# A change to a kernel

A Trainium2 kernel in Tile for eight cores. Each change is traced through the code before it is run; then its result is given, and at the end why.

## The inputs

From the reference program:

~~~python
kernel_name = 'mk_decoder_postln_d1_seqx_r8_a50914'
~~~

The reference program's inputs, by name, type and shape, before any split over the cores:

~~~text
x: bfloat16 [32, 128, 128]
ctx_1024: bfloat16 [32, 128, 128]
L0_attn_W_q: bfloat16 [128, 128]
L0_attn_W_k: bfloat16 [128, 128]
L0_attn_W_v: bfloat16 [128, 128]
L0_attn_W_o: bfloat16 [128, 128]
L0_attn_W_down_kv: bfloat16 [128, 32]
L0_attn_W_up_k: bfloat16 [32, 128]
L0_attn_W_up_v: bfloat16 [32, 128]
L0_xattn_Wv: bfloat16 [128, 128]
L0_xattn_bv: bfloat16 [128]
L0_xattn_Wo: bfloat16 [128, 128]
L0_xattn_bo: bfloat16 [128]
L0_ffn_ln_g: bfloat16 [128]
L0_ffn_ln_b: bfloat16 [128]
L0_ffn_router_w: bfloat16 [128, 8]
L0_ffn_eg: bfloat16 [8, 128]
L0_ffn_eb: bfloat16 [8, 128]
L0_ffn_W1: bfloat16 [8, 128, 512]
L0_ffn_b1: bfloat16 [8, 512]
L0_ffn_W2: bfloat16 [8, 128, 512]
L0_ffn_b2: bfloat16 [8, 512]
L0_ffn_Wo: bfloat16 [8, 512, 128]
L0_ffn_bo: bfloat16 [8, 128]
~~~

## The kernel

This version passes the check below. Parts that the changes do not touch are left out, as marked.

~~~python
import contextlib
import numpy as np
from concourse import mybir, bass, dve_ops
F32 = mybir.dt.float32
BF = mybir.dt.bfloat16
FH = mybir.dt.float16
I32 = mybir.dt.int32
U32 = mybir.dt.uint32
ALU = mybir.AluOpType
AF = mybir.ActivationFunctionType
AX = mybir.AxisListType
ET = mybir.EngineType
NOVT = 4
NOVB = 2 * NOVT
W0, W1_, W2_, W3_, W4, W5, W6, W7, W8, W9, W10 = (0, 0, 0, 0, 0, 0, 0, 0, 0, 0, 0)
def input_shard_spec():
    m = ("core_a", "core_b", "hbm")
    return {"x": (m, None, None), "ctx_1024": (m, None, None)}
def _pack(parts):
    off, cols, o = {}, [], 0
    for n, a in parts:
        a = np.asarray(a)
        full = np.zeros((128, a.shape[1]), a.dtype)
        full[: a.shape[0]] = a
        off[n] = (o, o + a.shape[1])
        cols.append(full)
        o += a.shape[1]
    return off, np.ascontiguousarray(np.concatenate(cols, axis=1))
# ... lines 29 to 77 left out
def kernel(tc, ins, outs):
    nc = tc.nc
    A = lambda n: ins["L0_attn_" + n]
    X = lambda n: ins["L0_xattn_" + n]
# ... lines 82 to 84 left out
    V = nc.vector
    PO = nc.gpsimd
    tt, ts, stt = V.tensor_tensor, V.tensor_scalar, V.scalar_tensor_tensor
    act = nc.scalar.activation
    SC = float(1.0 / np.sqrt(128.0))
    def mmx(out, lhsT, rhs, start, stop, **k):
        mm(out, lhsT=lhsT, rhs=rhs, start=start, stop=stop, skip_group_check=True, **k)
    def bc(ap, shape):
        return ap.to_broadcast(shape)
    def row(ap):
        return ap.rearrange("p (o t) -> p o t", o=1)
    with tc.sbuf_pool(name="sb", bufs=1) as P1, tc.sbuf_pool(name="sb2", bufs=3) as P2, contextlib.ExitStack() as ctx_stack:
        def sb(shape, dt, name):
            return P1.tile(shape, dt, name=name)
        def rot(shape, dt, name):
            return P2.tile(shape, dt, name=name)
# ... lines 101 to 110 left out
        def K(n, r0=0, r1=128):
            t, a, b = ctab[n]
            return t[r0:r1, a:b]
# ... lines 114 to 124 left out
        PO.affine_select(out=identh[:], in_=onesm[:], pattern=[[-1, 128]], compare_op=ALU.is_equal, fill=0.0, base=0, channel_multiplier=1)
        S, C, G_ = nc.sync.dma_start, nc.scalar.dma_start, PO.dma_start
# ... lines 127 to 170 left out
        PO_ = ctx_stack.enter_context(tc.psum_pool(name="po", bufs=1))
        PM = ctx_stack.enter_context(tc.psum_pool(name="pm", bufs=1))
        ps_stack = ctx_stack.enter_context(contextlib.ExitStack())
        PP = ps_stack.enter_context(tc.psum_pool(name="ps", bufs=1))
        def psum(shape, dt=F32):
            return PM.tile(shape, dt, name="m", bufs=3)
        late = []
        def sbank(k):
            return late[0].tile([128, 512], F32, name="x", bufs=4) if late else PP.tile([128, 512], F32, name=f"s{k}", bufs=2)
        with tc.manual_schedule():
            def warm(n, dst, start=False, w=None):
                w = w or dst.shape[-1]
                for _ in range(n):
                    mmx(dst[:, 0:w], wt[:, 0:128], wt[:, 0:w], start, False)
# ... lines 185 to 187 left out
            ST = sb([128, 256], BF, "ST")
# ... lines 189 to 196 left out
            MT = sb([64, 128], FH, "MT")
            V.tensor_copy(out=MT[:], in_=mt_ps[:])
            tt(out=MT[32:64, :], in0=mt_ps[32:64, :], in1=MT[32:64, :], op=ALU.subtract)
            xT = sb([128, 512], BF, "xT")
            act(out=xT[:], in_=xT_ps[:], func=AF.Copy)
            ak_ps = psum([128, 128])
# ... lines 203 to 214 left out
            for bh in range(2):
                sl = slice(256 * bh, 256 * bh + 256)
                act(out=kT[:, sl], in_=k_ps[bh][:, 0:256], func=AF.Copy)
                for j in range(4):
                    (V if bh == 0 else PO).tensor_scalar(out=km[:, j, sl], in0=kT[:, sl], scalar1=K("mask")[:, j:j + 1], scalar2=None, op0=ALU.mult)
                if bh == 0:
                    act(out=qx[:, :, :, 0, :], in_=qv, func=AF.Copy)
# ... lines 222 to 226 left out
            wx_ps = PO_.tile([128, 4, 128], F32, name="o", bufs=1)
# ... lines 228 to 232 left out
            vv = v_ps[:].rearrange("p b (h d) -> p b h d", h=16)
            act(out=vx[:, :, :, 0, 0:8], in_=vv, func=AF.Copy, scale=K("mAB")[:, 0:1])
            act(out=WoX[:], in_=wx_ps[:], func=AF.Copy)
            x1 = sb([128, 4, 128], F32, "x1"); x1h = sb([128, 4, 128], FH, "x1h")
            bl = sb([128, 4, 8, 2, 1], F32, "bl")
            mv1 = sb([128, 4, 2], F32, "mv1"); lv1 = sb([128, 4], F32, "lv1"); rs1 = sb([128, 4], F32, "rs1"); nm1 = sb([128, 4], F32, "nm1")
            def score_ops(n, k):
                bp, g = units[n]
                s2 = sbank(k)
                ops = []
                for j in range(4):
                    for b in range(2):
                        for h in range(2):
                            bb = 2 * bp + b
                            ops.append((s2[64 * h:64 * h + 64, :].rearrange("p (b j t) -> p b j t", b=2, j=4)[:, b, j, :],
                                        km[32 * g:32 * g + 32, j, bb * 128 + 64 * h:bb * 128 + 64 * h + 64],
                                        qx[32 * g:32 * g + 32, bb, h, k, :], j == 0 and b == 0, j == 3 and b == 1, (32 * g, 64 * h)))
                return s2, ops
            def scores(a, b):
                sa, oa = score_ops(a, 1) if a is not None and a < 8 else (None, [])
                sb_, ob_ = score_ops(b, 0) if b < 8 else (None, [])
                seq = []
                for i in range(8):
# ... lines 256 to 262 left out
                if oa:
                    pr = P2.tile([128, 2, 2, 4, 64], FH, name="pr", bufs=4)
                    act(out=pr[:, 1].rearrange("p b j t -> p (b j t)"), in_=sa[:], func=AF.Exp, scale=K("scol"))
                    act(out=pr[:, 0].rearrange("p b j t -> p (b j t)"), in_=sds[a][:], func=AF.Exp, scale=SC)
                    prs[a] = pr
            sds, prs = {}, {}
            units = [(bp, g) for bp in range(2) for g in range(4)]
            def pv(bp, g, pr, o_ps):
                for b in range(2):
                    for jj in range(2):
                        pair = 2 * g + jj
                        for k in range(2):
                            for hp in range(2):
                                oo = o_ps[64 * hp:64 * hp + 64, b, pair]
                                mmx(oo if k == 0 else oo[:, ::-1, :], pr[:, k, b, 2 * jj + hp, :],
                                    vx[:, 2 * bp + b, 2 * pair + hp].rearrange("p a c -> p (a c)"),
                                    g == 0 and b == 0 and jj == 0 and k == 0, g == 3 and b == 1 and jj == 1 and k == 1, tile_position=(0, 64 * hp))
            z1t, oTt, ont = {}, {}, {}
            def fin_a(bp, o_ps):
                bs = slice(2 * bp, 2 * bp + 2)
                o_v = o_ps[:, 0:288].rearrange("p (b a h d) -> p b a h d", b=2, a=8, h=2)
                V.reciprocal(out=bl[:, bs], in_=o_v[:, :, :, :, 8:9])
                on = rot([128, 32, 8], FH, "on")
                tt(out=on[:], in0=o_v.rearrange("p b a h d -> p (b a h) d")[:, :, 0:8], in1=bc(bl[:, bs].rearrange("p b a h o -> p (b a h) o"), [128, 32, 8]), op=ALU.mult)
                ont[bp] = on
            def fin_z(bp, za, zb):
                z1t[bp] = [za[:, 0:128], zb[:, 0:128] if zb is not None else za[:, 128:256]]
                for b in range(2):
                    mmx(z1t[bp][b], xT[:, (2 * bp + b) * 128:(2 * bp + b + 1) * 128], ident, b == 0 or zb is not None, False)
            def fin_b(bp):
                on = ont[bp]
                oT_ps = psum([128, 2, 128], FH)
                for b in range(2):
                    nc.tensor.transpose(oT_ps[:, b, :], on[:, 16 * b:16 * b + 16].rearrange("p a b -> p (a b)"), ident)
                oT = rot([128, 2, 128], FH, "oT")
                if bp == 0:
                    V.tensor_copy(out=oT[:], in_=oT_ps[:])
                else:
                    act(out=oT[:], in_=oT_ps[:], func=AF.Copy)
                oTt[bp] = oT
            def fin_c(bp):
                z1, oT = z1t[bp], oTt[bp]
                bs = slice(2 * bp, 2 * bp + 2)
                for b in range(2):
                    for hp in range(2):
                        for half in range(2):
                            mmx(z1[b][64 * half:64 * half + 64, :], oT[:, b, 64 * hp:64 * hp + 64], WoX[:, 2 * half + hp, :], False, hp == 1, tile_position=(0, 64 * half))
            def fin_s(bp):
                z1 = z1t[bp]
                bs = slice(2 * bp, 2 * bp + 2)
                s6 = [rot([128, 6], F32, f"bnst{b}") for b in range(2)]
                for b in range(2):
                    V.bn_stats(out=s6[b][:], in_=z1[b])
                for b in range(2):
                    V.bn_aggr(out=mv1[:, 2 * bp + b, :], in_=s6[b][:])
                act(out=lv1[:, bs], in_=mv1[:, bs, 1], func=AF.Ln, bias=epst[:, 0:1])
                act(out=rs1[:, bs], in_=lv1[:, bs], func=AF.Exp, scale=-0.5)
            def fin_d(bp):
                z1 = z1t[bp]
                bs = slice(2 * bp, 2 * bp + 2)
                b0 = 2 * bp
                stt(out=nm1[:, bs], in0=mv1[:, bs, 0], scalar=-1.0, in1=rs1[:, bs], op0=ALU.mult, op1=ALU.mult)
                def on_v(dst, b):
                    ts(out=dst[:, b0 + b, :], in0=z1[b], scalar1=mv1[:, b0 + b, 0:1], scalar2=rs1[:, b0 + b:b0 + b + 1], op0=ALU.subtract, op1=ALU.mult)
                def on_a(dst, b):
                    act(out=dst[:, b0 + b, :], in_=z1[b], func=AF.Identity, scale=rs1[:, b0 + b:b0 + b + 1], bias=nm1[:, b0 + b:b0 + b + 1])
                on = on_v if bp else on_a
                on(x1h, 0)
                on(x1h, 1)
                fx[bp] = on_a
            fx = {}
            def fin_x(bp):
                fx[bp](x1, 0)
                fx[bp](x1, 1)
# ... lines 337 to 339 left out
            def xat_a(bp):
                b0 = 2 * bp
                g_ps = psum([128, 2, 32])
                for b in range(2):
                    for g in range(4):
                        mmx(g_ps[32 * g:32 * g + 32, b, :], x1h[:, b0 + b, 32 * g:32 * g + 32], ct[:, b0 + b, 32 * g:32 * g + 32], b == 0, b == 1, tile_position=(0, 32 * g))
                gps[bp] = g_ps
            gps = {}
            def xat_g(bp):
                b0 = 2 * bp
                g_ps = gps[bp]
                bs = slice(b0, b0 + 2)
                stt(out=gm[:, bs, :], in0=g_ps[:], scalar=SC, in1=bc(row(K("neg")), [128, 2, 32]), op0=ALU.mult, op1=ALU.add)
                V.tensor_reduce(out=nmx[:, bs], in_=gm[:, bs, :], axis=AX.X, op=ALU.max, negate=True)
            def xat_e(bp):
                b0 = 2 * bp
                for b in range(b0, b0 + 2):
                    act(out=pe[:, b, :], in_=gm[:, b, :], func=AF.Exp, bias=nmx[:, b:b + 1], accum_out=sm[:, b:b + 1])
            def xat_b(bp):
                b0 = 2 * bp
                bs = slice(b0, b0 + 2)
                V.reciprocal(out=rsm[:, bs, 0], in_=sm[:, bs])
                tt(out=bd[:, bs, :], in0=pe[:, bs, :], in1=bc(rsm[:, bs], [128, 2, 32]), op=ALU.mult)
                o1_ps = psum([128, 256])
                for b in range(2):
                    for g in range(4):
                        mmx(o1_ps[32 * g:32 * g + 32, b * 128:(b + 1) * 128], bd[32 * g:32 * g + 32, b0 + b, :],
                            vpT[32 * g:32 * g + 32, (b0 + b) * 128:(b0 + b + 1) * 128], b == 0, b == 1, tile_position=(32 * g, 32 * g))
                o1t[bp] = o1_ps
            o1t = {}
            def xat_c(bp):
                V.tensor_copy(out=o1[:, 256 * bp:256 * bp + 256], in_=o1t[bp][:])
            colf = sb([128, 3], F32, "colf"); rwf = sb([128, 8], F32, "rwf"); GCr = sb([128, 136], F32, "GCr"); rl = sb([128, 8], FH, "rl")
            PO.tensor_copy(out=colf[:], in_=cols[:])
            PO.tensor_copy(out=rwf[:], in_=rw[:])
            PO.tensor_scalar(out=GCr[:, 128:136], in0=rwf[:], scalar1=colf[:, 1:2], scalar2=None, op0=ALU.mult)
            PO.tensor_scalar(out=GCr[:, 0:128], in0=K("cent"), scalar1=colf[:, 1:2], scalar2=None, op0=ALU.mult)
            wT = sb([128, 2, 128], BF, "wT"); cT = sb([128, 512], BF, "cT"); vpT = sb([128, 512], FH, "vpT")
            GC = sb([128, 264], FH, "GC"); brow = sb([128, 8], F32, "brow"); egT = sb([128, 6, 8], F32, "egT"); B2x = sb([128, 8, 4, 128], BF, "B2x")
            rh = GC[:, 128:136]
            gcp = []
            def prep(n):
# ... lines 382 to 390 left out
                if n == 2:
                    vp_ps = psum([128, 512])
                    mmx(vp_ps[:], wT[:, 0, :], cT[:], True, True)
                    ts(out=vpT[:], in0=vp_ps[:], scalar1=colf[:, 0:1], scalar2=None, op0=ALU.add)
                if n == 3:
                    gc_ps = psum([128, 272])
# ... lines 397 to 412 left out
                if n in (4, 5):
                    for e in range(4 * (n - 4), 4 * (n - 4) + 4):
                        PO.tensor_copy(out=B2x[:, e], in_=bc(egT[:, 2:6, e:e + 1], [128, 4, 128]))
            scores(None, 0)
            scores(0, 1)
            ts(out=vx[:, :, :, 1, 0:8], in0=vv, scalar1=K("mAB")[:, 1:2], scalar2=None, op0=ALU.mult)
            scores(1, 2)
            z2s = sb([128, 4, 128], F32, "z2s")
            mv2 = sb([128, 4, 2], F32, "mv2"); lv2 = sb([128, 2, 4], F32, "lv2"); rs3 = sb([128, 4], F32, "rs3"); rs2 = sb([128, 4], F32, "rs2")
            sd3 = sb([128, 4], F32, "sd3"); eq3 = sb([128, 4], F32, "eq3")
            nTh = sb([128, 512], FH, "nTh"); nTl = sb([128, 512], FH, "nTl"); dg = sb([128, 4, 128], FH, "dg")
            vs = sb([128, 4], F32, "vs"); junk = sb([128, 4, 128], FH, "junk"); vt = sb([128, 4], F32, "vt")
            x2 = sb([128, 4, 128], F32, "x2")
            m8 = sb([128, 4, 8], F32, "m8"); i8 = sb([128, 4, 8], U32, "i8"); lg = sb([128, 4, 8], F32, "lg")
            z2, xct, nTt, lgt = {}, {}, {}, {}
            def z_in(bp):
                z2[bp] = sbank(bp) if bp else sbank(0)
                mmx(z2[bp][:, 0:256], K("row0"), bc(row(bor[:]), [128, 2, 128]), True, False)
            def z_a(bp):
                for b in range(2):
                    mmx(z2[bp][:, b * 128:b * 128 + 128], o1[:, (2 * bp + b) * 128:(2 * bp + b + 1) * 128], wT[:, 1, :], False, b == 1)
            def z_e(bp):
                tt(out=z2s[:, 2 * bp:2 * bp + 2, :], in0=z2[bp][:, 0:256].rearrange("p (b d) -> p b d", b=2), in1=x1[:, 2 * bp:2 * bp + 2, :], op=ALU.add)
            def z_t(bp):
                nT_ps = psum([128, 256])
                for b in range(2):
                    nc.tensor.transpose(nT_ps[:, b * 128:(b + 1) * 128], z2s[:, 2 * bp + b, :], K("identf"))
                nTt[bp] = nT_ps
            def z_s(bp):
                s6 = [rot([128, 6], F32, f"bnst{b}") for b in range(2)]
                for b in range(2):
                    V.bn_stats(out=s6[b][:], in_=z2s[:, 2 * bp + b, :])
                for b in range(2):
                    V.bn_aggr(out=mv2[:, 2 * bp + b, :], in_=s6[b][:])
            def z_b(bp):
                sl = slice(256 * bp, 256 * bp + 256)
                bs = slice(2 * bp, 2 * bp + 2)
                act(out=nTh[:, sl], in_=nTt[bp][:], func=AF.Copy)
                tt(out=nTl[:, sl], in0=nTt[bp][:], in1=nTh[:, sl], op=ALU.subtract)
                act(out=lv2[:, 0, bs], in_=mv2[:, bs, 1], func=AF.Ln, bias=epst[:, 1:2], scale=1.0 + 1e-5)
                act(out=sd3[:, bs], in_=lv2[:, 0, bs], func=AF.Exp, scale=0.5)
                act(out=rs3[:, bs], in_=lv2[:, 0, bs], func=AF.Exp, scale=-0.5)
                for b in range(2 * bp, 2 * bp + 2):
                    act(out=dg[:, b, :], in_=ident, func=AF.Copy, scale=sd3[:, b:b + 1])
            def z_x2(bp):
                bs = slice(2 * bp, 2 * bp + 2)
                act(out=lv2[:, 1, bs], in_=mv2[:, bs, 1], func=AF.Ln, bias=epst[:, 0:1])
                act(out=rs2[:, bs], in_=lv2[:, 1, bs], func=AF.Exp, scale=-0.5)
                PO.tensor_scalar(out=eq3[:, bs], in0=mv2[:, bs, 1], scalar1=1e-5, scalar2=1e-10, op0=ALU.mult, op1=ALU.add)
                for b in range(2 * bp, 2 * bp + 2):
                    PO.tensor_scalar(out=x2[:, b, :], in0=z2s[:, b, :], scalar1=mv2[:, b, 0:1], scalar2=rs2[:, b:b + 1], op0=ALU.subtract, op1=ALU.mult)
            def z_b2(bp):
                lg_ps = psum([128, 2, 8])
                lgt[bp] = lg_ps
                xct[bp] = sbank(bp)
                xc_ps = xct[bp][:, 0:256].rearrange("p (b d) -> p b d", b=2)
                for b in range(2):
                    nh = nTh[:, (2 * bp + b) * 128:(2 * bp + b + 1) * 128]
                    mmx(lg_ps[:, b, :], nh, rh, b == 0, False)
                    mmx(lg_ps[:, b, :], nh, rl[:], False, False)
                    mmx(xc_ps[:, b, :], nh, GC[:, 0:128], b == 0, False)
                for b in range(2):
                    mmx(lg_ps[:, b, :], nTl[:, (2 * bp + b) * 128:(2 * bp + b + 1) * 128], rh, False, b == 1)
            def z_b3(bp):
                xc_ps = xct[bp][:, 0:256].rearrange("p (b d) -> p b d", b=2)
                for b in range(2):
                    mmx(xc_ps[:, b, :], dg[:, 2 * bp + b, :], GC[:, 136:264], False, b == 1)
            def z_c(bp):
                xc_ps = xct[bp][:, 0:256].rearrange("p (b d) -> p b d", b=2)
                for b in range(2 * bp, 2 * bp + 2):
                    act(out=junk[:, b, :], in_=xc_ps[:, b % 2, :], func=AF.Square, accum_out=vs[:, b:b + 1])
            def z_r(bp):
                for b in range(2):
                    bb = 2 * bp + b
                    stt(out=lg[:, bb, :], in0=lgt[bp][:, b, :], scalar=rs3[:, bb:bb + 1], in1=brow[:], op0=ALU.mult, op1=ALU.add)
                for b in range(2 * bp, 2 * bp + 2):
                    V.max(out=m8[:, b, :], in_=lg[:, b, :])
                for b in range(2 * bp, 2 * bp + 2):
                    V.max_index(out=i8[:, b, :], in_max=m8[:, b, :], in_values=lg[:, b, :])
            def acc_init(bp, js=range(4)):
                for j in js:
                    for b in (2 * bp, 2 * bp + 1):
                        mmx(acc[32 * b:32 * b + 32, j, :], K("identf")[:, j::4], x2[:, b, :], j == 0, False, tile_position=(0, 32 * b))
            for n in range(8):
# ... lines 497 to 499 left out
                if g == 0:
                    o_ps = sbank(0) if bp else PO_.tile([128, 512], F32, name="o", bufs=1)
# ... lines 502 to 513 left out
                if n == 4:
                    scores(7, 8)
                    fin_z(0, PO_.tile([128, 512], F32, name="o", bufs=1), None)
# ... lines 517 to 549 left out
            z_b(0)
            z_x2(0)
            z_b2(0)
            z_t(1)
            z_s(1)
            z_b3(0)
            z_r(0)
            z_b(1)
            z_c(0)
            z_b2(1)
            z_b3(1)
            acc = PO_.tile([128, 4, 128], F32, name="o", bufs=1)
            acc_init(0, (0, 1))
            z_r(1)
            z_c(1)
            dl = sb([128, 4], F32, "dl"); ex = sb([128, 4], F32, "ex")
            idf = sb([128, 4, 2], F32, "idf")
            oh = sb([128, 4, 2, 8], FH, "oh")
            def top2():
                V.tensor_copy(out=idf[:], in_=i8[:, :, 0:2])
                tt(out=dl[:], in0=m8[:, :, 1], in1=m8[:, :, 0], op=ALU.subtract)
                tt(out=oh[:].rearrange("p a b c -> p (a b) c"), in0=bc(row(K("iota8")), [128, 8, 8]),
                   in1=bc(idf[:].rearrange("p a (b o) -> p (a b) o", o=1), [128, 8, 8]), op=ALU.is_equal)
            def top2b():
                act(out=ex[:], in_=dl[:], func=AF.Exp)
            top2()
            top2b()
            z_x2(1)
            M = sb([128, 4, 8], FH, "M")
            tt(out=M[:], in0=oh[:, :, 0, :], in1=oh[:, :, 1, :], op=ALU.add)
            R_b = psum([128, 512])
            R_ps = R_b[:, 0:40].rearrange("p (a b) -> p a b", b=8)
            mmx(R_ps[:, 0:4, :].rearrange("p j e -> p (j e)"), K("tri"), M[:].rearrange("p j e -> p (j e)"), True, False)
            for j in range(3):
                mmx(R_ps[:, j + 1:4, :], K("ones"), bc(M[:, j:j + 1, :], [128, 3 - j, 8]), False, False)
            V.tensor_copy(out=Mp[:, :, 0:8], in_=M[:])
            for j in range(4):
                mmx(R_ps[:, 4, 0:1], Mp[:, j], K("ones")[:, 0:1], False, j == 3)
            acc_init(0, (2, 3))
            warm(7, sbank(0), True, 128)
            e1 = sb([128, 4], F32, "e1"); g12 = sb([128, 4, 2], F32, "g12"); r4 = sb([128, 4], F32, "r4")
            lv4 = sb([128, 4], F32, "lv4"); dum = sb([128, 4], F32, "dum")
            xh = sb([128, 4, 128], BF, "xh")
            g12h = sb([128, 4, 2], FH, "g12h")
            ge = sb([128, 4, 2, 8], FH, "ge"); gate = sb([128, 4, 8], FH, "gate")
            def gates_lead():
                stt(out=vt[:], in0=vs[:], scalar=1.0 / 128, in1=eq3[:], op0=ALU.mult, op1=ALU.add)
                act(out=lv4[:], in_=vt[:], func=AF.Ln)
                act(out=r4[:], in_=lv4[:], func=AF.Exp, scale=-0.5)
                act(out=dum[:, 0:1], in_=r4[:, 3:4], func=AF.Silu)
            def scale_x():
                for bp in range(2):
                    tt(out=xh[:, 2 * bp:2 * bp + 2, :], in0=xct[bp][:, 0:256].rearrange("p (b d) -> p b d", b=2), in1=bc(r4[:, 2 * bp:2 * bp + 2].rearrange("p (b o) -> p b o", o=1), [128, 2, 128]), op=ALU.mult)
            def gates_mid():
                ts(out=e1[:], in0=ex[:], scalar1=1.0, scalar2=None, op0=ALU.add)
                V.reciprocal(out=g12[:, :, 0], in_=e1[:])
                tt(out=g12[:, :, 1], in0=g12[:, :, 0], in1=ex[:], op=ALU.mult)
            def gates_tail():
                tt(out=ge[:].rearrange("p a b c -> p (a b) c"), in0=oh[:].rearrange("p a b c -> p (a b) c"),
                   in1=bc(g12[:].rearrange("p a (b o) -> p (a b) o", o=1), [128, 8, 8]), op=ALU.mult)
                V.tensor_copy(out=g12h[:], in_=g12[:])
                tt(out=gate[:], in0=ge[:, :, 0, :], in1=ge[:, :, 1, :], op=ALU.add)
            gates_lead()
            R = sb([128, 4, 8], F32, "R")
            sv = sb([128, 4, 8], F32, "sv")
            stt(out=sv[:], in0=R_ps[:, 0:4, :], scalar=1.0, in1=M[:], op0=ALU.add, op1=ALU.mult)
            cnt = sb([128, 1], F32, "cnt")
            V.tensor_copy(out=cnt[:], in_=R_ps[:, 4, 0:1])
            V.tensor_copy(out=R[:], in_=R_ps[:, 0:4, :])
            Pst = sb([128, 8, 4, 128], FH, "Pst")
            def build_p(e, eng):
                for j in range(4):
                    eng.tensor_scalar(out=Pst[:, e, j, :], in0=K("iota"), scalar1=sv[:, j, e:e + 1], scalar2=None, op0=ALU.is_equal)
            nb6 = sb([128, 6], F32, "nb6"); nov = sb([128, 1], FH, "nov"); novf = sb([128, 1], F32, "novf")
            ob = sb([128, 1], F32, "ob"); oe = sb([128, 1], F32, "oe"); obh = sb([128, 1], FH, "obh")
            B1 = sb([128, NOVB], F32, "B1"); B = sb([128, NOVB], FH, "B")
            gd1 = sb([128, 64], F32, "gd1"); gd2 = sb([128, 64], F32, "gd2"); gdm = sb([128, 1], F32, "gdm"); gdo = sb([128, 1], F32, "gdo")
            bad = sb([128, 1], FH, "bad"); badi = sb([1, 1], I32, "badi")
            eid = sb([1, NOVB], I32, "eid"); obb = sb([128, 8], F32, "obb")
            ts(out=nb6[:], in0=K("thr"), scalar1=cnt[:], scalar2=None, op0=ALU.is_lt)
            build_p(0, V)
            V.tensor_reduce(out=novf[:], in_=nb6[:], axis=AX.X, op=ALU.add)
            scale_x()
            build_p(1, V)
            V.tensor_copy(out=nov[:], in_=novf[:])
            gates_mid()
            ps_stack.close()
            PQ = ctx_stack.enter_context(tc.psum_pool(name="pq", bufs=1))
            def psx(shape, dt=F32):
                return PQ.tile(shape, dt, name="x", bufs=4)
            gates_tail()
            def ob_mm():
                ob_ps = psum([128, 40])
                mmx(ob_ps[:, 0:1], K("tri8"), nov[:], True, True)
                V.tensor_copy(out=ob[:], in_=ob_ps[:, 0:1])
                V.tensor_copy(out=obh[:], in_=ob_ps[:, 0:1])
                tt(out=oe[:], in0=ob[:], in1=novf[:], op=ALU.add)
            build_p(2, PO)
            def overflow_a():
                ts(out=B1[:], in0=K("kio"), scalar1=oe[:], scalar2=None, op0=ALU.is_lt)
                stt(out=B[:], in0=K("kio"), scalar=ob[:], in1=B1[:], op0=ALU.is_ge, op1=ALU.mult)
                eb_ps = psum([128, 64])
                mmx(eb_ps[:, 16:24], bc(obh[0:8], [8, 128]), identh[0:8, 0:8], True, False)
                mmx(eb_ps[0:1, 0:NOVB], K("pid8"), B[:], False, True)
                ebt.append(eb_ps)
            ebt = []
            def overflow_b():
                V.tensor_copy(out=eid[:], in_=ebt[0][0:1, 0:NOVB])
                ts(out=obb[:], in0=ebt[0][:, 16:24], scalar1=64.0, scalar2=-127.0, op0=ALU.mult, op1=ALU.add)
                _, evs = nc.values_load_multi_w_load_instructions(eid[0:1, 0:NOVB], engines=[ET.SP], min_val=0, max_val=7)
                for k in range(NOVB):
                    ev = evs[k]
                    S(out=stW[k][0][:, 0, :], in_=Fi("W1")[bass.ds(ev, 1)].rearrange("o d h -> d (o h)"))
                    S(out=stW[k][0][:, 1, :], in_=Fi("W2")[bass.ds(ev, 1)].rearrange("o d h -> d (o h)"))
                    S(out=stW[k][1][:], in_=Fi("Wo")[bass.ds(ev, 1)].rearrange("o (c p) d -> p (o c) d", p=128))
            def flag_a():
                rr = bl[:].rearrange("p a b c d -> p (a b c d)")
                PO.tensor_scalar(out=gd1[:], in0=rr, scalar1=1.2e-7, scalar2=None, op0=ALU.is_ge)
                PO.tensor_scalar(out=gd2[:], in0=rr, scalar1=4.0, scalar2=None, op0=ALU.is_le)
                PO.tensor_tensor(out=gd2[:], in0=gd2[:], in1=gd1[:], op=ALU.mult)
                PO.tensor_scalar(out=gdo[:], in0=oe[:], scalar1=float(NOVB) + 0.5, scalar2=None, op0=ALU.is_lt)
            def flag_b():
                V.tensor_reduce(out=gdm[:], in_=gd2[:], axis=AX.X, op=ALU.min)
                ts(out=bad[:], in0=gdm[:], scalar1=gdo[:], scalar2=0.5, op0=ALU.mult, op1=ALU.is_lt)
            def flag_c():
                bad_ps = psum([128, 64])
                mmx(bad_ps[0:1, 0:1], bad[:], K("ones")[:, 0:1], True, True)
                V.tensor_copy(out=badi[:], in_=bad_ps[0:1, 0:1])
            t1 = sb([128, 4, 8], F32, "t1"); t2 = sb([128, 4, 8], F32, "t2")
            t3 = sb([128, 4, 2, 8], F32, "t3"); os_ = sb([128, 4, 2], F32, "os")
            Bx = sb([128, NOVB, 64], FH, "Bx")
            egO = sb([128, 6, NOVB], F32, "egO")
            B2o = sb([128, NOVT, 4, 128], BF, "B2o")
            def overflow_slots():
                tt(out=t1[:], in0=R[:], in1=bc(row(obb[:]), [128, 4, 8]), op=ALU.add)
                stt(out=t2[:], in0=R[:], scalar=127.5, in1=t1[:], op0=ALU.is_gt, op1=ALU.mult)
                for c in range(2):
                    tt(out=t3[:, :, c, :], in0=oh[:, :, c, :], in1=t2[:], op=ALU.mult)
                V.tensor_reduce(out=os_[:].rearrange("p a b -> p (a b)"), in_=t3[:].rearrange("p a b c -> p (a b) c"), axis=AX.X, op=ALU.add)
                PO.tensor_copy(out=Bx[:], in_=bc(B[:].rearrange("p (k o) -> p k o", o=1), [128, NOVB, 64]))
            def overflow_params():
                eo_ps = psum([128, 6, NOVB])
                for w in range(2):
                    mmx(eo_ps[:, w, :], eg8[:, w, :], B[0:8, :], w == 0, False)
                for c in range(4):
                    mmx(eo_ps[:, 2 + c, :], b28[:, c * 128:(c + 1) * 128], B[0:8, :], False, c == 3)
                V.tensor_copy(out=egO[:], in_=eo_ps[:])
                for i in range(NOVT):
                    for hf in range(2):
                        PO.tensor_copy(out=B2o[:, i, :, 64 * hf:64 * hf + 64], in_=bc(egO[:, 2:6, 2 * i + hf:2 * i + hf + 1], [128, 4, 64]))
            def overflow_p(j):
                for c in range(2):
                    ts(out=Pov[c][:, j, :], in0=K("iov"), scalar1=os_[:, j, c:c + 1], scalar2=None, op0=ALU.is_equal)
                PO.tensor_tensor(out=Pov[2][:, j, :], in0=Pov[0][:, j, :], in1=Pov[1][:, j, :], op=ALU.add)
            NS = 64 * NOVB
            Pov = [sb([128, 4, NS], FH, f"Pov{c}") for c in range(3)]
            NT = 8 + NOVT
            st = [dict() for _ in range(NT)]
            def Pj(t, j):
                return Pst[:, t, j, :] if t < 8 else Pov[2][:, j, (t - 8) * 128:(t - 7) * 128]
            def gather(t):
                i = t - 8
                xg = psum([128, 132])
                for j in range(4):
                    mmx(xg[:, 0:128], xh[:, j, :], Pj(t, j), j == 0, False)
                st[t]["xg"] = xg
            def gather_e(t):
                i = t - 8
                xg = st[t]["xg"]
                xe = rot([128, 128], BF, "xe")
                if t < 8:
                    act(out=xe[:], in_=xg[:, 0:128], func=AF.Identity, scale=egT[:, 0, t:t + 1], bias=egT[:, 1, t:t + 1])
                else:
                    for hf in range(2):
                        k = 2 * i + hf
                        act(out=xe[:, 64 * hf:64 * hf + 64], in_=xg[:, 64 * hf:64 * hf + 64], func=AF.Identity, scale=egO[:, 0, k:k + 1], bias=egO[:, 1, k:k + 1])
                st[t]["xe"] = xe
            def gather_g(t):
                i = t - 8
                xg = st[t]["xg"]
                for j in range(4):
                    if t < 8:
                        mmx(xg[:, 128:129], Pj(t, j), gate[:, j, t:t + 1], False, j == 3)
                    else:
                        for c in range(2):
                            mmx(xg[:, 128:129], Pov[c][:, j, i * 128:(i + 1) * 128], g12h[:, j, c:c + 1], False, j == 3 and c == 1)
            def gather_s(t):
                xg = st[t]["xg"]
                gs = rot([128, 1], F32, "gs")
                act(out=gs[:], in_=xg[:, 128:129], func=AF.Copy)
                st[t]["gs"] = gs
            def scat(t):
                pt = psum([128, 4, 128], FH)
                for j in range(4):
                    nc.tensor.transpose(pt[:, j, :], Pj(t, j), ident)
                st[t]["pt"] = pt
            def g_op(t):
                G = P2.tile([128, 4, 128], FH, name="G", bufs=4)
                act(out=G[:], in_=st[t]["pt"][:], func=AF.Copy, scale=st[t]["gs"][:])
                st[t]["G"] = G
            def w_mm(t, w):
                i = t - 8
                xe = st[t]["xe"]
                if w == 1:
                    st[t]["sel"] = bc(K("id8")[:, t:t + 1], [128, 128]) if t < 8 else Bx[:, 2 * i:2 * i + 2].rearrange("p a b -> p (a b)")
                xx, sel = psx([128, 512]), st[t]["sel"]
                st[t][f"x{w}"] = xx
                for c in range(4):
# ... lines 758 to 760 left out
                    if t < 8:
                        mmx(xx[:, cs], (W1, W2)[w][:, t, cs], xe[:], w == 1 and c == 0, c == 3)
                    else:
                        for hf in range(2):
                            mmx(xx[:, c * 128 + 64 * hf:c * 128 + 64 * hf + 64], stW[2 * i + hf][0][:, w, cs], xe[:, 64 * hf:64 * hf + 64], w == 1 and c == 0 and hf == 0, c == 3 and hf == 1)
            def parts(t):
                return (slice(0, 256), slice(256, 512)) if t == NT - 1 else (slice(0, 512),)
            def u_op(t):
                u = rot([128, 512], FH, "u")
                b2 = (B2x[:, t] if t < 8 else B2o[:, t - 8]).rearrange("p a b -> p (a b)")
                for q in parts(t):
                    V.custom_op(dve_ops.TENSOR_ADD_SAT, out=u[:, q], in0=st[t]["x1"][:, q], in1=b2[:, q], s0=20.0, s1=-20.0)
                st[t]["u"] = u
            def s_op(t):
                sl_ = rot([128, 512], FH, "s")
                for q in parts(t):
                    act(out=sl_[:, q], in_=st[t]["u"][:, q], func=AF.Silu)
                st[t]["s"] = sl_
            def h_op(t):
                h = rot([128, 4, 128], FH, "h")
                for q in parts(t):
                    V.custom_op(dve_ops.TENSOR_MUL_SAT, out=h[:].rearrange("p a b -> p (a b)")[:, q], in0=st[t]["x0"][:, q], in1=st[t]["s"][:, q], s0=1e4, s1=-1e4)
                st[t]["h"] = h
            def wo_mm(t):
# ... lines 785 to 788 left out
                for c in range(4):
                    if t < 8:
                        mmx(y[:], h[:, c, :], W3[:, t, c, :], False, c == 3)
                    else:
                        for hf in range(2):
                            mmx(y[64 * hf:64 * hf + 64, :], h[:, c, 64 * hf:64 * hf + 64], stW[2 * i + hf][1][:, c, :], False, c == 3, tile_position=(0, 64 * hf))
# ... lines 795 to 797 left out
            def comb(t):
                for j in range(4):
                    mmx(acc[:, j, :], st[t]["G"][:].rearrange("p b (i j) -> p j b i", j=4)[:, j], st[t]["ys"][:], False, t == NT - 1 and j == 3)
            for t in range(NT + 3):
# ... lines 802 to 816 left out
                    warm(2, dm, True, 128)
                elif a:
                    gather_g(t)
                    gather_e(t)
                    gather_s(t)
                if b:
                    s_op(t - 1)
                    w_mm(t - 1, 0)
                if t == 1:
                    g_op(0)
                if a and t:
                    scat(t)
                    g_op(t)
                if t == 1:
                    overflow_a()
                if t == 2:
                    acc_init(1)
                if d and t != NT + 1:
                    comb(t - 3)
                if t in (1, 2, 4):
                    build_p({1: 3, 2: 5, 4: 7}[t], V)
                if t in (0, 2):
                    build_p(t + 4, PO)
                if t == 3:
                    overflow_slots()
                if t == 3:
                    overflow_params()
                for j in {4: (0, 1), 5: (2,), 6: (3,)}.get(t, ()):
                    overflow_p(j)
                if t == 7:
                    flag_a()
                if t == 8:
                    flag_b()
                if t == 9:
                    flag_c()
                if b:
                    h_op(t - 1)
                if t == 1:
                    overflow_b()
                if c:
                    wo_mm(t - 2)
                if t == NT + 1:
                    comb(t - 3)
            flag = nc.values_load(badi[0:1, 0:1], min_val=0, max_val=128)
            late.append(PQ)
            with tc.If(flag > 0, preferred_fallthrough_block=False):
                with tc.sbuf_pool(name="slow", bufs=1) as P4:
                    def sl4(shape, dt, name):
                        return P4.tile(shape, dt, name=name)
                    col = sl4([128, 1], F32, "col"); dd = sl4([128, 128], F32, "dd"); dn = sl4([128, 128], F32, "dn")
                    tt(out=dd[:], in0=identh[:], in1=K("iota"), op=ALU.mult)
                    V.tensor_reduce(out=col[:], in_=dd[:], axis=AX.X, op=ALU.add)
                    ts(out=dd[:], in0=K("iota"), scalar1=col[:], scalar2=None, op0=ALU.subtract)
                    ts(out=dn[:], in0=dd[:], scalar1=-1.0, scalar2=None, op0=ALU.mult)
                    tt(out=dd[:], in0=dd[:], in1=dn[:], op=ALU.max)
                    act(out=dd[:], in_=dd[:], func=AF.Exp, scale=-0.01)
                    va = sl4([128, 4, 16, 9], FH, "va")
                    for b in range(4):
                        tt(out=va[:, b], in0=vx[:, b, :, 0, :], in1=vx[:, b, :, 1, :], op=ALU.add)
                    for b in range(4):
                        onb = sl4([128, 16, 8], FH, "onb")
                        for g in range(4):
# ... lines 879 to 884 left out
                            mx4 = sl4([128, 4], F32, "mx4"); l4 = sl4([128, 4], F32, "l4"); r4_ = sl4([128, 4, 1], F32, "r4_")
                            stt(out=sd4[:], in0=s_ps[:].rearrange("p (j t) -> p j t", j=4), scalar=SC, in1=bc(row(dd[:]), [128, 4, 128]), op0=ALU.mult, op1=ALU.mult)
                            V.tensor_reduce(out=mx4[:], in_=sd4[:], axis=AX.X, op=ALU.max, negate=True)
                            for j in range(4):
                                act(out=pr4[:, j, :], in_=sd4[:, j, :], func=AF.Exp, bias=mx4[:, j:j + 1], accum_out=l4[:, j:j + 1])
                            V.reciprocal(out=r4_[:, :, 0], in_=l4[:])
                            tt(out=ph4[:], in0=pr4[:], in1=bc(r4_[:], [128, 4, 128]), op=ALU.mult)
# ... lines 892 to 909 left out
                        V.bn_aggr(out=mv1[:, b, :], in_=s6[:])
                        act(out=lv1[:, b:b + 1], in_=mv1[:, b, 1:2], func=AF.Ln, bias=epst[:, 0:1])
                        act(out=rs1[:, b:b + 1], in_=lv1[:, b:b + 1], func=AF.Exp, scale=-0.5)
                        ts(out=x1[:, b, :], in0=z4[:], scalar1=mv1[:, b, 0:1], scalar2=rs1[:, b:b + 1], op0=ALU.subtract, op1=ALU.mult)
                        V.tensor_copy(out=x1h[:, b, :], in_=x1[:, b, :])
                    for bp in range(2):
# ... lines 916 to 925 left out
                        z_b(bp)
                        z_x2(bp)
                        z_b2(bp)
                        z_b3(bp)
# ... lines 930 to 932 left out
                    top2b()
                    gates_lead()
                    gates_mid()
                    scale_x()
                    gates_tail()
                    for e in range(8):
                        sel = bc(K("id8")[:, e:e + 1], [128, 128])
                        for b in range(4):
                            xg = psum([128, 128])
                            mmx(xg[:], xh[:, b, :], ident, True, True)
                            xe4 = sl4([128, 128], BF, "xe4")
                            act(out=xe4[:], in_=xg[:], func=AF.Identity, scale=egT[:, 0, e:e + 1], bias=egT[:, 1, e:e + 1])
                            xx = [sbank(0), sbank(1)]
                            for c in range(4):
# ... lines 947 to 951 left out
                            V.custom_op(dve_ops.TENSOR_ADD_SAT, out=u4[:], in0=xx[1][:], in1=B2x[:, e].rearrange("p a b -> p (a b)"), s0=20.0, s1=-20.0)
                            act(out=s4[:], in_=u4[:], func=AF.Silu)
                            V.custom_op(dve_ops.TENSOR_MUL_SAT, out=h4[:], in0=xx[0][:], in1=s4[:], s0=1e4, s1=-1e4)
                            y4 = psum([128, 128])
# ... lines 956 to 959 left out
                            ts(out=ys4[:], in0=y4[:], scalar1=1e4, scalar2=-1e4, op0=ALU.min, op1=ALU.max)
                            V.tensor_copy(out=gt4[:], in_=gate[:, b, e:e + 1])
                            stt(out=x2[:, b, :], in0=ys4[:], scalar=gt4[:], in1=x2[:, b, :], op0=ALU.mult, op1=ALU.add)
                    acc_init(0)
                    acc_init(1)
                    act(out=dum[:, 0:1], in_=s4[:, 0:1], func=AF.Sqrt, bias=epst[:, 0:1], scale=0.0)
            act(out=dum[:, 1:2], in_=st[NT - 1]["s"][:, 0:1], func=AF.Sqrt, bias=epst[:, 0:1], scale=0.0)
            sd5 = sb([128, 4], F32, "sd5")
            mv5 = sb([128, 4, 2], F32, "mv5"); rs5 = sb([128, 4], F32, "rs5")
            s6 = [rot([128, 6], F32, f"bnst{b}") for b in range(4)]
            mine = [sb([128, 2, 128], BF, f"mine{i}") for i in range(2)]
            def ln_b(i):
                for b in (2 * i, 2 * i + 1):
                    V.bn_stats(out=s6[b][:], in_=acc[:, b, :])
            def ln_s(i):
                for b in (2 * i, 2 * i + 1):
                    V.bn_aggr(out=mv5[:, b, :], in_=s6[b][:])
                act(out=sd5[:, 2 * i:2 * i + 2], in_=mv5[:, 2 * i:2 * i + 2, 1], func=AF.Sqrt, bias=epst[:, 0:1])
            def ln_r(i):
                V.reciprocal(out=rs5[:, 2 * i:2 * i + 2], in_=sd5[:, 2 * i:2 * i + 2])
            def ln_n(i):
                for b in (2 * i, 2 * i + 1):
                    ts(out=mine[i][:, b % 2, :], in0=acc[:, b, :], scalar1=mv5[:, b, 0:1], scalar2=rs5[:, b:b + 1], op0=ALU.subtract, op1=ALU.mult)
# ... lines 983 to 989 left out
            ln_n(1)
        every = [sb([128, 8, 2, 128], BF, f"every{i}") for i in range(2)]
        with tc.collective(replica_groups=[list(range(8))], shared_outs=[every[0][:], every[1][:]], sems=2) as cc:
            n = [cc.remote_dma_broadcast_einops(every[i][:], mine[i][:], remote_sem=cc.sems[i], repeat="R p a b -> S p R a b") for i in range(2)]
# ... lines 994 to 998 left out
~~~

## The check

Each version is built for the chip and then run in the instruction-level simulator with its race detector on. The run must end, and the outputs must be finite and agree with the reference within bounds. A version can fail by a data race, a semaphore race, a deadlock, NaN or inf, wrong values, a read of memory that it has not written, or a refusal by the build. The simulator fills memory that was never written with NaN and refuses most reads of bytes that still belong to an earlier tile. Tile gives a tile its slot at its first write; tiles of one tag take their slots in the order in which the code first writes them, while other ready work may be reordered; a deadlock over slots is found when the kernel is built.

## Change 1, to the kernel above

~~~diff
--- before.py
+++ after.py
@@ -454,11 +454,11 @@
                 act(out=rs3[:, bs], in_=lv2[:, 0, bs], func=AF.Exp, scale=-0.5)
                 for b in range(2 * bp, 2 * bp + 2):
                     act(out=dg[:, b, :], in_=ident, func=AF.Copy, scale=sd3[:, b:b + 1])
+                PO.tensor_scalar(out=eq3[:, bs], in0=mv2[:, bs, 1], scalar1=1e-5, scalar2=1e-10, op0=ALU.mult, op1=ALU.add)
             def z_x2(bp):
                 bs = slice(2 * bp, 2 * bp + 2)
                 act(out=lv2[:, 1, bs], in_=mv2[:, bs, 1], func=AF.Ln, bias=epst[:, 0:1])
                 act(out=rs2[:, bs], in_=lv2[:, 1, bs], func=AF.Exp, scale=-0.5)
-                PO.tensor_scalar(out=eq3[:, bs], in0=mv2[:, bs, 1], scalar1=1e-5, scalar2=1e-10, op0=ALU.mult, op1=ALU.add)
                 for b in range(2 * bp, 2 * bp + 2):
                     PO.tensor_scalar(out=x2[:, b, :], in0=z2s[:, b, :], scalar1=mv2[:, b, 0:1], scalar2=rs2[:, b:b + 1], op0=ALU.subtract, op1=ALU.mult)
             def z_b2(bp):
@@ -574,9 +574,20 @@
                 act(out=ex[:], in_=dl[:], func=AF.Exp)
             top2()
             top2b()
-            z_x2(1)
             M = sb([128, 4, 8], FH, "M")
             tt(out=M[:], in0=oh[:, :, 0, :], in1=oh[:, :, 1, :], op=ALU.add)
+            e1 = sb([128, 4], F32, "e1"); g12 = sb([128, 4, 2], F32, "g12"); r4 = sb([128, 4], F32, "r4")
+            lv4 = sb([128, 4], F32, "lv4"); dum = sb([128, 4], F32, "dum")
+            xh = sb([128, 4, 128], BF, "xh")
+            g12h = sb([128, 4, 2], FH, "g12h")
+            ge = sb([128, 4, 2, 8], FH, "ge"); gate = sb([128, 4, 8], FH, "gate")
+            def gates_lead():
+                stt(out=vt[:], in0=vs[:], scalar=1.0 / 128, in1=eq3[:], op0=ALU.mult, op1=ALU.add)
+                act(out=lv4[:], in_=vt[:], func=AF.Ln)
+                act(out=r4[:], in_=lv4[:], func=AF.Exp, scale=-0.5)
+            gates_lead()
+            z_x2(1)
+            act(out=dum[:, 0:1], in_=rs2[:, 3:4], func=AF.Silu)
             R_b = psum([128, 512])
             R_ps = R_b[:, 0:40].rearrange("p (a b) -> p a b", b=8)
             mmx(R_ps[:, 0:4, :].rearrange("p j e -> p (j e)"), K("tri"), M[:].rearrange("p j e -> p (j e)"), True, False)
@@ -587,18 +598,8 @@
                 mmx(R_ps[:, 4, 0:1], Mp[:, j], K("ones")[:, 0:1], False, j == 3)
             acc_init(0, (2, 3))
             warm(7, sbank(0), True, 128)
-            e1 = sb([128, 4], F32, "e1"); g12 = sb([128, 4, 2], F32, "g12"); r4 = sb([128, 4], F32, "r4")
-            lv4 = sb([128, 4], F32, "lv4"); dum = sb([128, 4], F32, "dum")
-            xh = sb([128, 4, 128], BF, "xh")
-            g12h = sb([128, 4, 2], FH, "g12h")
-            ge = sb([128, 4, 2, 8], FH, "ge"); gate = sb([128, 4, 8], FH, "gate")
-            def gates_lead():
-                stt(out=vt[:], in0=vs[:], scalar=1.0 / 128, in1=eq3[:], op0=ALU.mult, op1=ALU.add)
-                act(out=lv4[:], in_=vt[:], func=AF.Ln)
-                act(out=r4[:], in_=lv4[:], func=AF.Exp, scale=-0.5)
-                act(out=dum[:, 0:1], in_=r4[:, 3:4], func=AF.Silu)
-            def scale_x():
-                for bp in range(2):
+            def scale_x(bps=(0, 1)):
+                for bp in bps:
                     tt(out=xh[:, 2 * bp:2 * bp + 2, :], in0=xct[bp][:, 0:256].rearrange("p (b d) -> p b d", b=2), in1=bc(r4[:, 2 * bp:2 * bp + 2].rearrange("p (b o) -> p b o", o=1), [128, 2, 128]), op=ALU.mult)
             def gates_mid():
                 ts(out=e1[:], in0=ex[:], scalar1=1.0, scalar2=None, op0=ALU.add)
@@ -609,16 +610,11 @@
                    in1=bc(g12[:].rearrange("p a (b o) -> p (a b) o", o=1), [128, 8, 8]), op=ALU.mult)
                 V.tensor_copy(out=g12h[:], in_=g12[:])
                 tt(out=gate[:], in0=ge[:, :, 0, :], in1=ge[:, :, 1, :], op=ALU.add)
-            gates_lead()
             R = sb([128, 4, 8], F32, "R")
             sv = sb([128, 4, 8], F32, "sv")
-            stt(out=sv[:], in0=R_ps[:, 0:4, :], scalar=1.0, in1=M[:], op0=ALU.add, op1=ALU.mult)
-            cnt = sb([128, 1], F32, "cnt")
-            V.tensor_copy(out=cnt[:], in_=R_ps[:, 4, 0:1])
-            V.tensor_copy(out=R[:], in_=R_ps[:, 0:4, :])
             Pst = sb([128, 8, 4, 128], FH, "Pst")
-            def build_p(e, eng):
-                for j in range(4):
+            def build_p(e, eng, js=range(4)):
+                for j in js:
                     eng.tensor_scalar(out=Pst[:, e, j, :], in0=K("iota"), scalar1=sv[:, j, e:e + 1], scalar2=None, op0=ALU.is_equal)
             nb6 = sb([128, 6], F32, "nb6"); nov = sb([128, 1], FH, "nov"); novf = sb([128, 1], F32, "novf")
             ob = sb([128, 1], F32, "ob"); oe = sb([128, 1], F32, "oe"); obh = sb([128, 1], FH, "obh")
@@ -626,10 +622,16 @@
             gd1 = sb([128, 64], F32, "gd1"); gd2 = sb([128, 64], F32, "gd2"); gdm = sb([128, 1], F32, "gdm"); gdo = sb([128, 1], F32, "gdo")
             bad = sb([128, 1], FH, "bad"); badi = sb([1, 1], I32, "badi")
             eid = sb([1, NOVB], I32, "eid"); obb = sb([128, 8], F32, "obb")
+            scale_x((0,))
+            stt(out=sv[:], in0=R_ps[:, 0:4, :], scalar=1.0, in1=M[:], op0=ALU.add, op1=ALU.mult)
+            build_p(0, V, (0, 1))
+            scale_x((1,))
+            build_p(0, V, (2, 3))
+            cnt = sb([128, 1], F32, "cnt")
+            V.tensor_copy(out=cnt[:], in_=R_ps[:, 4, 0:1])
+            V.tensor_copy(out=R[:], in_=R_ps[:, 0:4, :])
             ts(out=nb6[:], in0=K("thr"), scalar1=cnt[:], scalar2=None, op0=ALU.is_lt)
-            build_p(0, V)
             V.tensor_reduce(out=novf[:], in_=nb6[:], axis=AX.X, op=ALU.add)
-            scale_x()
             build_p(1, V)
             V.tensor_copy(out=nov[:], in_=novf[:])
             gates_mid()
@@ -700,7 +702,7 @@
             def overflow_p(j):
                 for c in range(2):
                     ts(out=Pov[c][:, j, :], in0=K("iov"), scalar1=os_[:, j, c:c + 1], scalar2=None, op0=ALU.is_equal)
-                PO.tensor_tensor(out=Pov[2][:, j, :], in0=Pov[0][:, j, :], in1=Pov[1][:, j, :], op=ALU.add)
+                (V if j == 3 else PO).tensor_tensor(out=Pov[2][:, j, :], in0=Pov[0][:, j, :], in1=Pov[1][:, j, :], op=ALU.add)
             NS = 64 * NOVB
             Pov = [sb([128, 4, NS], FH, f"Pov{c}") for c in range(3)]
             NT = 8 + NOVT
@@ -841,7 +843,7 @@
                     overflow_slots()
                 if t == 3:
                     overflow_params()
-                for j in {4: (0, 1), 5: (2,), 6: (3,)}.get(t, ()):
+                for j in {4: (0,), 5: (1,), 6: (2,), 7: (3,)}.get(t, ()):
                     overflow_p(j)
                 if t == 7:
                     flag_a()
~~~

### Trace

**Step 1. The hunks, in order.**
- Hunk 1: the Pool write of `eq3[:, bs]` moves from `z_x2(bp)` to the end of `z_b(bp)`. It touches `eq3` and `mv2`.
- Hunk 2: the allocations of `e1, g12, r4, lv4, dum, xh, g12h, ge, gate` and `gates_lead` move up. `gates_lead()` now runs before `z_x2(1)`. The Silu into `dum[:, 0:1]` leaves `gates_lead` and becomes one ACT line after `z_x2(1)`, reading `rs2[:, 3:4]`.
- Hunk 3: `scale_x` takes `bps`, default `(0, 1)`. It touches `xct[bp]` (PSUM, tags `s0` and `s1`), `r4` and `xh`.
- Hunk 4: the `gates_lead()` call and the three reads of `R_ps` leave this place, and `build_p` takes `js`.
- Hunk 5: the new VectorE order is `scale_x((0,))`, `sv`, `build_p(0, V, (0, 1))`, `scale_x((1,))`, `build_p(0, V, (2, 3))`, `cnt`, `R`, `nb6`, `novf`, `build_p(1, V)`.
- Hunk 6: the sum into `Pov[2][:, 3, :]` moves from Pool to VectorE.
- Hunk 7: `overflow_p` goes from trips 4, 4, 5, 6 to trips 4, 5, 6, 7 for j = 0, 1, 2, 3.

**Step 2. Is `mv2` written when `eq3` reads it in `z_b`?** The same function already reads it: `act(out=lv2[:, 0, bs], in_=mv2[:, bs, 1], ...)`. For bp = 1 the printed calls give `z_s(1)`, then `z_b(1)`, and `z_s` writes `mv2[:, 2:4, :]` through `bn_aggr`. For bp = 0 the call of `z_s(0)` is in left-out lines, but the ACT read needs the same bytes at the same place. The operands are SBUF fp32, so Pool touches no PSUM here. Its columns 0:2 and 2:4 are both filled, since `z_b` is called for 0 and for 1.

**Step 3. Does `gates_lead` at its new place find every input?** Its first line reads `vs` and `eq3`. `vs[:, 0:2]` comes from `z_c(0)` and `vs[:, 2:4]` from `z_c(1)`, both called above `top2()`. `eq3` is complete after `z_b(1)`. With the old position of `eq3`, columns 2:4 would have been missing here, but hunk 1 puts that write ahead. `vt` is allocated beside `junk`. `lv4` and `r4` are allocated just above the function, and both are written over all four columns.

**Step 4. Can the new order lock the engines?** VectorE runs the `M` add, then the `vt` operation, then the copy into `Mp`. The `vt` operation waits for the ACT squares of `z_c(1)` and for Pool's `eq3`. Those squares wait for the matmuls of `z_b3(1)`, which are issued before any matmul on `M`. Pool's `eq3[:, 2:4]` stands behind the `x2` operations of `z_x2(0)`, whose `rs2[:, 0:2]` came from ACT earlier.

ACT then runs `ex`, the Ln of `vt`, the Exp into `r4`, the two activations of `z_x2(1)` and the Silu. Each waits only on work written above it. PE's `R_ps` matmuls wait for `M` and `Mp`, and nothing above those waits for `R_ps`. Every edge points backwards in the code, so no cycle appears from data.

**Step 5. The moved Silu.** It reads column 3 of `rs2`. `z_x2(1)` has bs = 2:4 and writes `rs2[:, 2:4]` one call earlier. `dum` is allocated in the moved group. A missing table would give garbage, but the Trainium skill (ScalarE: Activation LUTs) says the compiler back end places a load before every activation that needs one. `dum` feeds no result in the printed lines.

**Step 6. The slow branch.** There `z_b(bp)` and `z_x2(bp)` are called for both bp, so `eq3` is recomputed. `gates_lead()` reads it afterwards and writes `r4`. `scale_x()` takes the default `(0, 1)` and fills `xh` for all four b. The Silu no longer runs there, and the later Sqrt into `dum[:, 0:1]` writes that column without needing it.

**Step 7. Is `R_b` still held when its three reads come later?** `R_b = psum([128, 512])` has tag `m` with three slots. Its slot passes to the third `m` tile after it. Between `R_b` and `V.tensor_copy(out=R[:], ...)`, the printed lines contain `scale_x`, `sv`, `build_p` and `cnt`, none of which calls `psum`. So no `m` tile is first written before the last read of `R_b`. `novf` and `nov` still precede `ob_mm`'s definition, and that function reads `nov` and `novf`.

**Step 8. Does `warm(7, sbank(0), ...)` overwrite what `scale_x((0,))` reads?** `xct[0]` is `sbank(0)`, and the warm tile takes the next `s0` allocation. Tag `s0` has two slots, so the warm tile takes the other slot, that of the `s0` tile before `xct[0]`. `xct[1]` is tag `s1`. Both `scale_x` calls stand before `ps_stack.close()`, so the later `pq` tiles come after the reads.

**Step 9. First, middle and last writes of `Pst` and `xh`.** `sv` is written before `build_p(0, V, (0, 1))`, which fills j = 0, 1. The second call fills j = 2, 3, so `Pst[:, 0]` is whole. `build_p(1, V)` uses the default of four. `scale_x((0,))` writes `xh[:, 0:2]` and `scale_x((1,))` writes `xh[:, 2:4]`, both before the loop. `cnt` is copied before `nb6` reads it, and `R` is written before `overflow_slots` at t = 3.

Is there a bank conflict when VectorE reads `R_ps[:, 0:4]` while PE still writes column 4 of that bank? The builder orders same-bank accesses of two engines within a tensor, so the read waits.

**Step 10. Is `Pov[2][:, 3, :]` written before tile 8 is gathered?** NT = 12. Trip 4 writes j = 0, trip 5 j = 1, trip 6 j = 2 and trip 7 j = 3. `gather(8)` is the first reader: it runs j = 0..3 over `Pov[2][:, j, 0:128]`. The line that calls `gather` lies in the left-out part of the loop (802 to 816).

If it gathered one tile ahead, trip 7 would read j = 3 before trip 7 writes it. The printed siblings `gather_g(t)`, `gather_e(t)` and `gather_s(t)` sit under `a` and work on tile t in trip t, as does `scat(t)`. They agree with a gather of tile t in trip t, so tile 8 in trip 8, after all four writes. This supports the order, although the call itself is unseen.

**Step 11. The engine of the j = 3 sum.** Both inputs are fp16 in SBUF on 128 partitions and the output is fp16 in SBUF, so VectorE may run it. Both inputs start at partition 0, so the quadrant hazard in the Trainium skill (VectorE: DVE Perf Modes) does not apply. `Pov[0]` and `Pov[1]` at j = 3 are written by the two `ts` lines directly above, and Tile sets the waits, same engine included. `os_` is complete since t = 3.

**Step 12. Space.** No tile is added or enlarged, and no PSUM tag changes, so no sum is needed.

**Step 13. Weighing.** No step followed a fault to its end. The riskiest new access is the gather of tile 8 over `Pov[2][:, 3, :]`, now written in trip 7 by `7: (3,)`. The pairing with `gather_g(t)` under `a` places that read in trip 8. The second is `vt` reading `eq3[:, 2:4]`, closed by the moved Pool line in `z_b`. The forecast is that the version finishes with the right values. The remaining doubt sits with the unseen `gather` call.

Verdict before the run: it passes the check (chance of passing: 87 in 100).

### Result

The version passed the check.

## Why change 1 passed

A near version read memory that it had not written, or went out of bounds:

~~~text
concourse.bass_interp.WorkerFailure: Worker process crashed during simulation: 1 (exit code 1), 2 (exit code 1), 3 (exit code 1), 4 (exit code 1), 5 (exit code 1), 6 (exit code 1), 7 (exit code 1), 8 (exit code 1)
Worker 1 raised RuntimeError: Attempt to read data for sbuf tensor eq3_394 (id: 96) accessed memory that's partially uninitialized
(The other workers' errors are in this exception's `raised`, and on stderr.)
~~~

From that version to this one:

~~~diff
--- before.py
+++ after.py
@@ -455,9 +455,9 @@
                 for b in range(2 * bp, 2 * bp + 2):
                     act(out=dg[:, b, :], in_=ident, func=AF.Copy, scale=sd3[:, b:b + 1])
+                PO.tensor_scalar(out=eq3[:, bs], in0=mv2[:, bs, 1], scalar1=1e-5, scalar2=1e-10, op0=ALU.mult, op1=ALU.add)
             def z_x2(bp):
                 bs = slice(2 * bp, 2 * bp + 2)
                 act(out=lv2[:, 1, bs], in_=mv2[:, bs, 1], func=AF.Ln, bias=epst[:, 0:1])
                 act(out=rs2[:, bs], in_=lv2[:, 1, bs], func=AF.Exp, scale=-0.5)
-                PO.tensor_scalar(out=eq3[:, bs], in0=mv2[:, bs, 1], scalar1=1e-5, scalar2=1e-10, op0=ALU.mult, op1=ALU.add)
                 for b in range(2 * bp, 2 * bp + 2):
                     PO.tensor_scalar(out=x2[:, b, :], in0=z2s[:, b, :], scalar1=mv2[:, b, 0:1], scalar2=rs2[:, b:b + 1], op0=ALU.subtract, op1=ALU.mult)
@@ -703,5 +703,5 @@
                 for c in range(2):
                     ts(out=Pov[c][:, j, :], in0=K("iov"), scalar1=os_[:, j, c:c + 1], scalar2=None, op0=ALU.is_equal)
-                PO.tensor_tensor(out=Pov[2][:, j, :], in0=Pov[0][:, j, :], in1=Pov[1][:, j, :], op=ALU.add)
+                (V if j == 3 else PO).tensor_tensor(out=Pov[2][:, j, :], in0=Pov[0][:, j, :], in1=Pov[1][:, j, :], op=ALU.add)
             NS = 64 * NOVB
             Pov = [sb([128, 4, NS], FH, f"Pov{c}") for c in range(3)]
@@ -844,5 +844,5 @@
                 if t == 3:
                     overflow_params()
-                for j in {4: (0, 1), 5: (2,), 6: (3,)}.get(t, ()):
+                for j in {4: (0,), 5: (1,), 6: (2,), 7: (3,)}.get(t, ()):
                     overflow_p(j)
                 if t == 7:
~~~

This version holds because `eq3` is now complete before `gates_lead()` reads it. `gates_lead()` was moved above `z_x2(1)`, and its first line, `stt(out=vt[:], in0=vs[:], scalar=1.0 / 128, in1=eq3[:], ...)`, reads all four columns. The Pool line `PO.tensor_scalar(out=eq3[:, bs], ...)` was moved from `z_x2` into `z_b`. `z_b(0)` fills columns 0:2 and `z_b(1)` fills 2:4, both called above `top2()`. Its input `mv2[:, bs, 1]` is ready, since `z_s(1)` precedes `z_b(1)` and the Ln in `z_b` reads the same bytes.

The near version moved `gates_lead()` too, but left the Pool line in `z_x2`. Only `z_x2(0)` had then run, so columns 2:4 were never written. The message names that tensor, without the columns: "sbuf tensor eq3_394 ... accessed memory that's partially uninitialized". Of the three differing places, only this one writes `eq3`.

In the kernel before the change the same read was safe because `z_x2(1)` stood above the `gates_lead()` call.

The rule is the check's own: a version can fail by a read of memory that it has not written. Waits follow accesses already traced, so a write that comes later in the code cannot serve an earlier read.

The moved Silu reads `rs2[:, 3:4]` just after `z_x2(1)` writes it.

The trace in hindsight. The forecast was right. Step 3 decided it: it said that with the old position of `eq3` "columns 2:4 would have been missing here", which is the near version's message. Step 2 closed the other half, the readiness of `mv2`.

One detail is false. Step 9 says PE writes "column 4 of that bank": `R_ps[:, 4, 0:1]` with `b=8` is column 32 of `R_b`. The conclusion about ordering stands, since the bank is the same.

Step 10 rested on a left-out line, the call of `gather`, inferred from `gather_g(t)` under `a`. The pass shows no read of `Pov[2][:, 3, :]` before trip 7 writes it. The result also settles the doubts of steps 4, 7 and 8 about cycles and slots; chip behaviour was not run.

To carry over. When a reader of a whole tile is moved above one of several calls that each fill a slice, check that every slice's writer has moved ahead of it too, and that the moved writer's own inputs are ready there.
